# A change to a kernel

A Trainium2 kernel in raw Bass. Each change is traced through the code before it is run; then its result is given, and at the end why.

## The inputs

From the reference program:

~~~python
kernel_name = 'mk_gnn_preln_d1_gnn_r8_429d09'
_drawn_inputs = setup_inputs
def setup_inputs(seed: int=0):
    np.random.seed(seed)
    _w = jnp.asarray
    def _rec_inputs():
        import jax
        import jax.numpy as jnp
        _gk = jax.random.key(seed)
        x = -8.776e-05 + 1 * jax.random.normal(jax.random.fold_in(_gk, 1), (6250, 256), jnp.float32)
        _s = jax.random.randint(jax.random.fold_in(_gk, 2), (100000,), 0, 6250, jnp.int32)
        _d = jax.random.randint(jax.random.fold_in(_gk, 3), (100000,), 0, 6250, jnp.int32)
        _loop = jnp.arange(6250, dtype=jnp.int32)
        src = jnp.concatenate([_s, _d, _loop])
        dst = jnp.concatenate([_d, _s, _loop])
        _o = jnp.argsort(dst, stable=True)
        src = src[_o]
        dst = dst[_o]
        edge_type_8 = jax.random.randint(jax.random.fold_in(_gk, 12), (206250,), 0, 8, jnp.int32)
        return (x, src, dst, edge_type_8)
    x, src, dst, edge_type_8 = _rec_inputs()
    def _L0_gnn_setup():
        import jax, jax.numpy as jnp
        import numpy as np
        N_NODES = 2500
        N_EDGES = 80000
        D = 256
        N_RELS = 8
        N_BASES = 4
        LN_EPS = 1e-05
        key = jax.random.key(seed)
        ks = jax.random.split(key, 8)
        node_feats = jax.random.normal(ks[0], (N_NODES, D), dtype=jnp.float32)
        src = jax.random.randint(ks[1], (N_EDGES,), 0, N_NODES, dtype=jnp.int32)
        dst = jax.random.randint(ks[2], (N_EDGES,), 0, N_NODES, dtype=jnp.int32)
        edge_types = jax.random.randint(ks[3], (N_EDGES,), 0, N_RELS, dtype=jnp.int32)
        basis = jax.random.normal(ks[4], (N_BASES, D, D), dtype=jnp.float32) * (1.0 / np.sqrt(D))
        comp = jax.random.normal(ks[5], (N_RELS, N_BASES), dtype=jnp.float32) * (1.0 / np.sqrt(N_BASES))
        loop_w = jax.random.normal(ks[6], (D, D), dtype=jnp.float32) * (1.0 / np.sqrt(D))
        h_bias = jnp.zeros((D,), dtype=jnp.float32)
        ln_gamma = jnp.ones((D,), dtype=jnp.float32)
        ln_beta = jnp.zeros((D,), dtype=jnp.float32)
        return {'node_feats': node_feats, 'src': src, 'dst': dst, 'edge_types': edge_types, 'basis': basis, 'comp': comp, 'loop_w': loop_w, 'h_bias': h_bias, 'ln_gamma': ln_gamma, 'ln_beta': ln_beta}
    _L0_gnn_all = _L0_gnn_setup()
    _L0_gnn_in = {k: v for k, v in _L0_gnn_all.items() if k in ('basis', 'comp', 'loop_w', 'h_bias', 'ln_gamma', 'ln_beta')}
    del _L0_gnn_all
    return {'x': x, 'src': src, 'dst': dst, 'edge_type_8': edge_type_8, 'L0_gnn_basis': _L0_gnn_in['basis'], 'L0_gnn_comp': _L0_gnn_in['comp'], 'L0_gnn_loop_w': _L0_gnn_in['loop_w'], 'L0_gnn_h_bias': _L0_gnn_in['h_bias'], 'L0_gnn_ln_gamma': _L0_gnn_in['ln_gamma'], 'L0_gnn_ln_beta': _L0_gnn_in['ln_beta']}
def setup_inputs(seed=0):
    import zlib
    import numpy as np
    out = dict(_drawn_inputs(seed))
    spreads = {'L0_gnn_h_bias': (0.0, 0.567), 'L0_gnn_ln_gamma': (1.0, 0.2), 'L0_gnn_ln_beta': (0.0, 0.1)}
    factors = {}
    for name, (base, spread) in spreads.items():
        noise = np.random.default_rng([zlib.crc32(name.encode()), seed]).standard_normal(out[name].shape)
        drawn = base * np.exp(spread * noise) if base else spread * noise
        out[name] = jnp.asarray(drawn.astype(out[name].dtype))
    for name, factor in factors.items():
        out[name] = (out[name] * factor).astype(out[name].dtype)
    return out
~~~

## The kernel

This version passes the check below. Parts that the changes do not touch are left out, as marked.

~~~python
from contextlib import ExitStack
import numpy as np
import concourse.bass as bass
from concourse import mybir
F32 = mybir.dt.float32
I32 = mybir.dt.int32
U8 = mybir.dt.uint8
ALU = mybir.AluOpType
ACT = mybir.ActivationFunctionType
AX = mybir.AxisListType.X
P = 128
EPS = 1e-5
def build_rgcn(nc, x, src, dst, etype, basis, comp, loop_w, h_bias, ln_gamma, ln_beta, out):
    N, D = x.shape
    E = src.shape[0]
    NB = basis.shape[0]
    NR = comp.shape[0]
    HALVES = D // P
    KB = HALVES * NB
    GT = 6
    SG = 11
    WIN = 32
    STEP = 2 * P
    ST = SG * GT
    NG = -(-E // (GT * P))
    NT = NG * GT
    S_LAST = N // STEP
    LAST_G = NG - S_LAST * SG
    LAST_T = -(-E // P) - (NG - 1) * GT
    assert 0 < LAST_G <= SG and ST <= P
    AW = 2 * STEP + 2 * WIN
    SETTLED = 4
    SETTLED_LAST = 1
    APART = 2
    assert SETTLED_LAST == 1 and LAST_G > 3
    COL0 = 3
    BUILD = COL0 - 1
    SP_TILE = (8, GT - 1)
    COL_TILES = ((7, GT - 2), (7, GT - 1), (9, GT - 1), (10, GT - 2), (10, GT - 1))
    OFF_POOL = (SP_TILE,) + COL_TILES
    ROW_B = 4 * D
    LOADS = 32
    CHUNKS = P // LOADS
    DVE_TILES, ACT_TILES = (0, 3), (1, 2, 4)
    DVE_STEPS = tuple((n,) for n in range(8))
    DVE_CHUNKS = [(i, c) for i in DVE_TILES for c in range(CHUNKS)]
    ACT_CHUNKS = [(i, c) for i in ACT_TILES for c in range(CHUNKS)]
    TURNS = ((6, (0, 1)), (8, (2,)), (10, (3, 4)))
    NEV = len(TURNS)
    NCT = len(COL_TILES)
    FUSE = 3
    NDC, NAC = len(DVE_CHUNKS), len(ACT_CHUNKS)
    assert sorted(i for _, tiles in TURNS for i in tiles) == list(range(NCT))
    OFF = 16
    STAGES = 5
    GS = 9
    BACK = 6
    BLOCKS = -(-N // P)
    BATCH = 10
    assert LAST_G < SG and COL0 < S_LAST - 1 and GS + 2 == SG
    EB = -(-NT // P)
    FULL_T, REST_E = E // P, E % P
    MAIN_T = (FULL_T // P) * P
    REST_T = FULL_T - MAIN_T
    ROWS = N // P
    REST_N = N - ROWS * P
    CR = 6
    NCHUNK = ROWS // CR
    XS = 6
    assert ROWS % CR == 0 and NCHUNK > XS
    NPAIR = N // STEP
    assert N - NPAIR * STEP == REST_N
    AGG_ROWS = -(-(N + P) // P) * P
    DB = NB * D
    h_table = nc.dram_tensor("h_table", [N, D], F32, kind="Internal").ap()
    row_table = nc.dram_tensor("row_table", [S_LAST, P], I32, kind="Internal").ap()
    agg_table = nc.dram_tensor("agg_table", [AGG_ROWS, DB], F32, kind="Internal").ap()
    ctx = ExitStack()
    with ctx:
        def sb(name, shape, dt=F32):
            return ctx.enter_context(nc.sbuf_tensor(name, shape, dt))
        def ps(name, shape):
            return ctx.enter_context(nc.psum_tensor(name, shape, F32))
        def sem(name):
            return ctx.enter_context(nc.semaphore(name))
        ident = sb("ident", [P, P])
        ones = sb("ones", [P, P])
        below = sb("below", [P, P])
        NW = (S_LAST + 1) * SG
        early = sb("early", [P, 5 * NW])
        iota_i = early[:, 0:NW].bitcast(I32)
        iota_win = sb("iota_win", [P, WIN])
        iota_rel = sb("iota_rel", [P, NR])
        waste_i = sb("waste_i", [P, 1], I32)
        waste = sb("waste", [P, 1])
        step_base = early[:, NW:2 * NW]
        least = early[:, 2 * NW:3 * NW].rearrange("p (s j) -> p s j", j=SG)
        basis_sb = sb("basis_sb", [P, NB, HALVES, D])
        loop_sb = sb("loop_sb", [P, HALVES, D])
        comp_sb = sb("comp_sb", [P, NR, NB])
        bias_sb = sb("bias_sb", [P, D])
        gamma_sb = sb("gamma_sb", [P, D])
        beta_sb = sb("beta_sb", [P, D])
        acc = sb("acc", [P, KB, AW])
        typ_comp_mem = sb("typ_comp", [P, ST * NB * NR])
        acc_mem = acc[:, :, :].rearrange("p c n -> p (c n)")
        assert 2 * EB * P <= KB * AW
        rawf = [m.rearrange("p (b e) -> p b e", e=P) for m in (
            acc_mem[:, 0:EB * P], acc_mem[:, EB * P:2 * EB * P], typ_comp_mem[:, 0:EB * P])]
        raw = [m.bitcast(I32) for m in rawf]
        srcT = sb("srcT", [P, EB * P])
        dstT = sb("dstT", [P, EB * P])
        typT = sb("typT", [P, EB * P])
        dloc = sb("dloc", [P, NG, GT])
        room = early[:, 3 * NW:3 * NW + NG]
        offs = early[:, 4 * NW:4 * NW + NG]
        offs_i = sb("offs_i", [1, (S_LAST + 1) * OFF], I32)
        lim = sb("lim", [P, 4])
        okay = sb("okay", [P, 4])
        flag_i = sb("flag_i", [1, 1], I32)
        hT_mem = sb("hT", [P, HALVES * N])
        hT = hT_mem[:, :].rearrange("p (h n) -> p h n", n=N)
        xc = [hT_mem[:, i * CR * D:(i + 1) * CR * D].rearrange("p (r d) -> p r d", d=D) for i in range(XS)]
        late = XS * CR * D
        gath_late = hT_mem[:, late:late + (SG - GS) * GT * D].rearrange("p (j t d) -> p j t d", t=GT, d=D)
        assert late + (SG - GS) * GT * D <= HALVES * N
        gT = [early[:, i * D:(i + 1) * D].rearrange("p (h e) -> p h e", h=HALVES) for i in range(len(COL_TILES))]
        stage_h = [early[:, i * D:(i + 1) * D] for i in range(STAGES)]
        assert max(STAGES, len(COL_TILES)) * D <= 5 * NW
        col_act = dstT[0:1, 0:NAC * LOADS].bitcast(I32)
        assert (NAC + NDC) * LOADS <= EB * P
        xr = sb("xr", [REST_N, D])
        col_dve = dstT[0:1, NAC * LOADS:(NAC + NDC) * LOADS].bitcast(I32)
        bn = sb("bn", [P, CR, 6])
        mv = [sb(f"mv{i}", [P, CR, 2]) for i in range(2)]
        eps_sb = sb("eps_sb", [P, 1])
        rstd = [sb(f"rstd{i}", [P, CR]) for i in range(XS)]
        nmr = [sb(f"nmr{i}", [P, CR]) for i in range(XS)]
        bn_g = sb("bn_g", [P, GT, 6])
        mv_g = [sb(f"mv_g{i}", [P, GT, 2]) for i in range(2)]
        RS = 3
        rstd_g = [sb(f"rstd_g{i}", [P, GT]) for i in range(RS)]
        nmr_g = [sb(f"nmr_g{i}", [P, GT]) for i in range(RS)]
        src_now = sb("src_now", [P, ST], I32)
        row_at = sb("row_at", [S_LAST, P], I32)
        row_now = sb("row_now", [1, P], I32)
        gath = sb("gath", [P, GS, GT, D])
        gath_b = gath[:, :, :, :].bitcast(U8)
        h_bytes = h_table.rearrange("n d -> (n d)").bitcast(U8)
        typ_is = sb("typ_is", [P, ST, NR])
        typ_comp = typ_comp_mem[:, :].rearrange("p (t b r) -> p t b r", b=NB, r=NR)
        here = sb("here", [P, GT, WIN])
        MS = 3
        M = sb("M", [P, MS, GT, NB, WIN])
        SLOTS = range(3)
        REST = 2
        PAIR = ((0, P), (1, P))
        LAST_TILES = PAIR + ((REST, REST_N),)
        x_nt = [sb(f"x_nt{q}", [P, D]) for q in SLOTS]
        h_nt = [sb(f"h_nt{q}", [P, D]) for q in SLOTS]
        hT_nt = [sb(f"hT_nt{q}", [P, HALVES, P]) for q in SLOTS]
        z_nt = [sb(f"z_nt{q}", [P, D]) for q in SLOTS]
        bn_nt = [sb(f"bn_nt{q}", [P, 6]) for q in SLOTS]
        mv_nt = [sb(f"mv_nt{q}", [P, 2]) for q in SLOTS]
        rstd_nt = [sb(f"rstd_nt{q}", [P, 1]) for q in SLOTS]
        nmr_nt = [sb(f"nmr_nt{q}", [P, 1]) for q in SLOTS]
        y_nt = [sb(f"y_nt{q}", [P, D]) for q in SLOTS]
        g_src = src_now[:, 0:1]
        g_dst_i = src_now[:, 1:2]
        g_dst = sb("g_dst", [P, 1])
        g_first = sb("g_first", [P, 2])
        g_coef = sb("g_coef", [P, NB])
        g_tc = typ_comp[:, 0, :, :]
        g_ti = typ_is[:, 0, :]
        g_rows = gath[:, 0, 0, :]
        g_wide = gath[:, 1, 0, 0:P]
        g_same = gath[:, 1, 1, 0:P]
        g_prev = gath[:, 1, 2, 0:P]
        g_M = gath[:, 2, 0:2, :].rearrange("p t (a e) -> p (t a) e", a=2)
        g_sums = gath[:, 3, 0:NB, :].rearrange("p t d -> p (t d)")
        g_zero = gath[:, 4, 0:NB, :].rearrange("p t d -> p (t d)")
        agg_nt = [gath[:, 5 + q, 0:NB, :].rearrange("p t d -> p (t d)") for q in SLOTS]
        aggT_nt = [hT_mem[:, q * DB:(q + 1) * DB] for q in SLOTS]
        p_sum = [ps(f"p_sum{i}", [P, 512]) for i in range(MS)]
        p_out = [ps(f"p_out{q}", [P, 512]) for q in SLOTS]
        p_wide = ps("p_wide", [P, 1024])
        w_gamma, w_beta = p_wide[:, 0:D], p_wide[:, D:2 * D]
        at = 512
        w_coef = p_wide[:, at:at + ST * NB].rearrange("p (t b) -> p t b", b=NB)
        at += ST * NB
        w_win = p_wide[:, at:at + WIN]
        at += WIN
        w_rel = p_wide[:, at:at + NR]
        at += NR
        w_comp = p_wide[:, at:at + NR * NB].rearrange("p (b r) -> p b r", r=NR)
        at += NR * NB
# ... lines 197 to 227 left out
        s_row = sem("s_row")
        s_hld = [sem(f"s_hld{i}") for i in range(STAGES)]
        s_hTp = sem("s_hTp")
        s_hTe = sem("s_hTe")
# ... lines 232 to 258 left out
        g_clear = sem("g_clear")
        g_staged = sem("g_staged")
        g_gath = sem("g_gath")
        g_wid = sem("g_wid")
        g_tr = sem("g_tr")
        g_mk = sem("g_mk")
        g_mm = sem("g_mm")
        g_copied = sem("g_copied")
        g_added = sem("g_added")
        g_ld = [sem(f"g_ld{q}") for q in SLOTS]
        g_aT = sem("g_aT")
        g_aTc = sem("g_aTc")
        block = ctx.enter_context(nc.Block())
        def hold(eng, semaphore, value):
            eng.wait_ge(semaphore, value)
            eng.sem_inc(held, 1)
        def tiles_in(groups, j):
            return LAST_T if groups < SG and j == groups - 1 else GT
        def pool_tiles(s, j):
            if isinstance(s, int) and s == S_LAST:
                return tiles_in(LAST_G, j) if j < LAST_G else 0
            if isinstance(s, int) and s < COL0:
                return GT
            return GT - len([1 for jr, _ in OFF_POOL if j == jr])
        def gathered(s, j):
            if isinstance(s, int):
                return 16 * sum(pool_tiles(k, j) for k in range(s + 1))
            upto = 16 * sum(pool_tiles(k, j) for k in range(COL0 + 1))
            return (s - COL0) * (16 * pool_tiles(COL0, j)) + upto
        def with_columns(s):
            return not isinstance(s, int) or COL0 <= s < S_LAST
        def rows_at(s, j):
            if j < GS:
                return gath[:, j, :, :]
            if isinstance(s, int) and s == 0:
                return gath_late[:, j - GS, :, :]
            return gath[:, j - BACK, :, :]
        def block_rows(k):
            return min(P, N - k * P)
        def block_bank(k):
            return p_out[REST] if k % 2 == 0 else p_out[1]
        def batch_of(j):
            return range(j * BATCH, min(BLOCKS, (j + 1) * BATCH))
        def last_of(q):
            return 0 if q == REST else S_LAST - 1
        def first_rows_in(eng):
            for j in range(SG):
                eng.wait_ge(s_gath[j], 16 * GT)
        def bn_steps(i):
            return 0 if i == 0 else 4 * i - 2
        pads = (0, N - 1, NR)
        x_rows = x[0:ROWS * P, :].rearrange("(p r) d -> p r d", p=P)
        h_rows = h_table[0:ROWS * P, :].rearrange("(p r) d -> p r d", p=P)
        SRC, DST, TYP = range(3)
        PARTS = ((SRC, 0, 1), (DST, 0, EB), (SRC, 1, EB), (TYP, 0, EB))
        G_BATCH = 4
        batches = [(part, n, b, min(G_BATCH, b1 - b)) for part, (n, b0, b1) in enumerate(PARTS)
                   for b in range(b0, b1, G_BATCH)]
        ends = [max(i for i, batch in enumerate(batches) if batch[0] == part) for part in range(len(PARTS))]
        listT = (srcT, dstT, typT)
        def tr_bank(i):
            return (p_wide[:, 0:512], p_wide[:, 512:1024], p_sum[0][:, :], p_sum[1][:, :])[i % 4]
        def sp_load_nt(sp, q, row, rows):
            sp.dma_start(x_nt[q][0:rows, :], x[bass.ds(row, rows), :]).then_inc(s_ld[q], 16)
            sp.dma_start(h_nt[q][0:rows, :], h_table[bass.ds(row, rows), :]).then_inc(s_ld[q], 16)
        def sp_store_nt(sp, q, k, row, rows):
            sp.wait_ge(s_res[q], k + 1)
            sp.dma_start(out[bass.ds(row, rows), :], y_nt[q][0:rows, :]).then_inc(s_out[q], 16)
        def sp_node_tiles(sp, k, row, tiles, sums=None):
            for i, (q, rows) in enumerate(tiles):
                if sums is not None:
                    sums(q, row + i * P, rows)
                sp_load_nt(sp, q, row + i * P, rows)
            for i, (q, rows) in enumerate(tiles):
                sp_store_nt(sp, q, k, row + i * P, rows)
            for q, rows in tiles:
                hold(sp, s_out[q], k * 16 + 16)
        @block.sync
        def _(sp):
            def load_list(n, a, b0):
                sp.dma_start(raw[n][:, b0:MAIN_T // P, :],
                             a[b0 * P * P:MAIN_T * P].rearrange("(b t e) -> t b e", t=P, e=P)).then_inc(s_raw[n], 16)
                sp.wait_ge(s_pad, n + 1)
                if REST_T:
                    sp.dma_start(raw[n][0:REST_T, EB - 1, :],
                                 a[MAIN_T * P:FULL_T * P].rearrange("(t e) -> t e", e=P)).then_inc(s_raw[n], 16)
                if REST_E:
                    sp.dma_start(raw[n][REST_T:REST_T + 1, EB - 1, 0:REST_E],
                                 a[FULL_T * P:E].rearrange("(t e) -> t e", t=1)).then_inc(s_raw[n], 16)
            def load_x(c):
                if c >= XS:
                    sp.wait_ge(s_hd[c % XS], 16 * (c // XS))
                sp.dma_start(xc[c % XS][:, :, :], x_rows[:, c * CR:(c + 1) * CR, :]).then_inc(s_x[c % XS], 16)
            sp.dma_start(raw[SRC][:, 0, :], src[0:P * P].rearrange("(t e) -> t e", e=P)).then_inc(s_src0, 16)
            sp.dma_start(xr[:, :], x[ROWS * P:N, :]).then_inc(s_xr, 16)
            load_x(0)
            load_list(DST, dst, 0)
            load_x(1)
            load_x(2)
            load_list(SRC, src, 1)
            load_list(TYP, etype, 0)
            sp.dma_start(comp_sb[:, :, :].rearrange("p r b -> p (r b)"),
                         comp.rearrange("r b -> (r b)").partition_broadcast(P)).then_inc(s_comp, 16)
            sp.dma_start(row_at[:, :], src[0:S_LAST * ST * P].rearrange("(s t e) -> s t e", t=ST, e=P)[
                :, SP_TILE[0] * GT + SP_TILE[1], :]).then_inc(s_rsrc, 16)
            for c in range(3, NCHUNK):
                load_x(c)
            for to, what in ((basis_sb[:, :, :, :], basis.rearrange("b (h p) o -> p b h o", p=P)),
                             (loop_sb[:, :, :], loop_w.rearrange("(h p) o -> p h o", p=P)),
                             (bias_sb[:, :], h_bias.partition_broadcast(P)),
                             (gamma_sb[:, :], ln_gamma.partition_broadcast(P)),
                             (beta_sb[:, :], ln_beta.partition_broadcast(P))):
                sp.dma_start(to, what).then_inc(s_par, 16)
            sp.wait_ge(s_rscale, 1)
            sp.dma_start(row_table[:, :], row_at[:, :]).then_inc(s_rtab, 16)
            sp.wait_ge(s_flag, 1)
            windows = sp.value_load(flag_i[0:1, 0:1], min_val=0, max_val=1)
            for i in range(XS):
                sp.wait_ge(s_hd[i], 16 * len(range(i, NCHUNK, XS)))
            sp.wait_ge(s_hr, 16)
            def list_rows(s):
                sp.dma_start(row_now[0:1, :], row_table[bass.ds(s, 1), :]).then_inc(s_rnow, 16)
            def edges(s, tile, e0, n):
                j, t = tile
                at = s * (ST * P) + ((j * GT + t) * P + e0)
                return src[bass.ds(at, n)].rearrange("(a e) -> a e", a=1)
            def list_columns(s):
                for n, i in enumerate(DVE_TILES):
                    sp.dma_start(col_dve[0:1, n * P:(n + 1) * P], edges(s, COL_TILES[i], 0, P)).then_inc(s_colsd, 16)
                for n, i in enumerate(ACT_TILES):
                    sp.dma_start(col_act[0:1, n * P:(n + 1) * P], edges(s, COL_TILES[i], 0, P)).then_inc(s_colsa, 16)
            def fetch_rows(s):
                hold(sp, s_rnow, (s - COL0) * 16 + 16)
                j, t = SP_TILE
                for p0 in range(0, P, LOADS):
                    _, at = nc.values_load_multi_w_load_instructions(
                        row_now[0:1, p0:p0 + LOADS], engines=[mybir.EngineType.SP], min_val=0,
                        max_val=(N - 1) * ROW_B,
                        skip_runtime_bounds_check_because="the copy that uses it checks its own bounds")
                    for i in range(LOADS):
                        p = p0 + i
                        sp.dma_start(gath_b[p:p + 1, j, t, :],
                                     h_bytes[bass.ds(at[i], ROW_B)].rearrange("(a e) -> a e", a=1)
                                     ).then_inc(s_row, 16)
            def load_block(k):
                if k >= STAGES:
                    sp.wait_ge(s_hTp, k - STAGES + 1)
                rows = block_rows(k)
                sp.dma_start(stage_h[k % STAGES][0:rows, :], h_table[k * P:k * P + rows, :]).then_inc(s_hld[k % STAGES], 16)
            with sp.If(windows):
                for q, rows in PAIR:
                    sp_load_nt(sp, q, q * P, rows)
                sp_load_nt(sp, REST, NPAIR * STEP, REST_N)
                sp.wait_ge(s_rtab, 16)
                def store_and_load(s):
                    for q, rows in PAIR:
                        sp_store_nt(sp, q, s - 1, s * STEP - STEP + q * P, rows)
                        sp_load_nt(sp, q, s * STEP + q * P, rows)
                for s in range(1, COL0):
                    for k in range(BLOCKS):
                        if s == (BUILD - 1 if k < STAGES else BUILD):
                            load_block(k)
                    store_and_load(s)
                with nc.Fori(COL0, S_LAST, engines=[mybir.EngineType.SP], hint_back_edge=True) as s:
                    list_columns(s)
                    list_rows(s)
                    hold(sp, s_agg, s * SG - SG + (SP_TILE[0] + 1))
                    fetch_rows(s)
                    store_and_load(s)
                for q, rows in PAIR:
                    sp_store_nt(sp, q, S_LAST - 1, (S_LAST - 1) * STEP + q * P, rows)
                sp_store_nt(sp, REST, 0, NPAIR * STEP, REST_N)
            with sp.Else():
                sp.wait_ge(g_zeroed, 1)
                sp.dma_start(agg_table.rearrange("(j p) c -> p j c", p=P),
                             g_zero.unsqueeze(1).to_broadcast([P, AGG_ROWS // P, DB])).then_inc(g_clear, 16)
                sp.wait_ge(g_added, 16 * NT)
                def load_sums(q, row, rows):
                    sp.dma_start(agg_nt[q][0:rows, :], agg_table[bass.ds(row, rows), :]).then_inc(g_ld[q], 16)
                with sp.Fori(0, NPAIR) as i:
                    sp_node_tiles(sp, i, i * STEP, PAIR, load_sums)
                sp_node_tiles(sp, 0, NPAIR * STEP, ((REST, REST_N),), load_sums)
            sp.wait_ge(s_out[0], 16 * NPAIR)
            sp.wait_ge(s_out[1], 16 * NPAIR)
            sp.wait_ge(s_out[REST], 16)
        @block.gpsimd
        def _(pool):
            pool.memset(ident[:, :], 0.0).then_inc(s_const, 1)
            pool.memset(ones[:, :], 1.0).then_inc(s_const, 1)
            pool.wait_ge(s_const, 2)
            pool.affine_select(out=ident[:, :], in_=ident[:, :], compare_op=ALU.not_equal, fill=1.0,
                               base=0, pattern=[[-1, P]], channel_multiplier=1).then_inc(s_const, 1)
            pool.memset(eps_sb[:, :], EPS).then_inc(s_eps, 1)
            for n in (DST, SRC, TYP):
                pool.memset(raw[n][:, EB - 1, :], pads[n]).then_inc(s_pad, 1)
            pool.affine_select(out=below[:, :], in_=ones[:, :], compare_op=ALU.is_gt, fill=0.0,
                               base=0, pattern=[[-1, P]], channel_multiplier=1)
            pool.iota(iota_i[:, 0:WIN], pattern=[[1, WIN]], base=0, channel_multiplier=0)
            pool.iota(waste_i[:, :], pattern=[[0, 1]], base=N, channel_multiplier=1).then_inc(s_const, 1)
            pool.wait_ge(s_const, 4)
            pool.tensor_copy(iota_win[:, :], iota_i[:, 0:WIN])
            pool.tensor_copy(iota_rel[:, :], iota_i[:, 0:NR])
            pool.tensor_copy(waste[:, :], waste_i[:, :]).then_inc(s_const, 1)
            pool.wait_ge(s_const, 5)
            pool.iota(iota_i[:, :], pattern=[[-STEP, S_LAST + 1], [0, SG]], base=STEP, channel_multiplier=0)
            pool.memset(least[:, :, 0:SETTLED_LAST], 0.0)
            pool.memset(least[:, 0:S_LAST, SETTLED_LAST:SETTLED], 0.0)
            pool.memset(least[:, S_LAST, SETTLED_LAST:SG], float(STEP))
            pool.memset(least[:, 0:S_LAST, SETTLED:SG], float(STEP)).then_inc(s_const, 1)
            def gather(table, to, index, semaphore):
                pool.indirect_dma_start(to, None, table,
                                        bass.IndirectOffsetOnAxis(ap=index, axis=0)).then_inc(semaphore, 16)
            pool.wait_ge(s_stage, 2)
            for j in range(SG):
                for t in range(GT):
                    gather(x, rows_at(0, j)[:, t, :], src_now[:, j * GT + t:j * GT + t + 1], s_gath[j])
            pool.wait_ge(s_flag, 1)
            windows = pool.value_load(flag_i[0:1, 0:1], min_val=0, max_val=1)
            for i in range(XS):
                pool.wait_ge(s_hd[i], 16 * len(range(i, NCHUNK, XS)))
            pool.wait_ge(s_hr, 16)
            def superstep(s, groups):
                for j in range(groups):
                    if j >= GS:
                        hold(pool, s_agg, s * SG + (j - BACK + 1))
                    elif j + BACK in range(GS, SG) and not (isinstance(s, int) and s == 1):
                        hold(pool, s_agg, (s - 1) * SG + (j + BACK + 1))
                    else:
                        hold(pool, s_agg, (s - 1) * SG + (j + 1))
                    if j == 0 or j == GT:
                        hold(pool, s_stage, s * 2 + (1 if j == 0 else 2))
                    for t in range(pool_tiles(s, j)):
                        rows = REST_E if groups < SG and j == groups - 1 and t == LAST_T - 1 and REST_E else P
                        c = j * GT + t
                        gather(h_table, rows_at(s, j)[0:rows, t, :], src_now[0:rows, c:c + 1], s_gath[j])
            with pool.If(windows):
                for s in range(1, COL0):
                    superstep(s, SG)
                with nc.Fori(COL0, S_LAST, engines=[mybir.EngineType.Pool], hint_back_edge=True) as s:
                    superstep(s, SG)
                superstep(S_LAST, LAST_G)
            with pool.Else():
                first_rows_in(pool)
                pool.wait_ge(g_clear, 16)
                with pool.Fori(0, NT) as k:
                    hold(pool, g_staged, k + 1)
                    gather(h_table, g_rows, g_src, g_gath)
                    hold(pool, g_copied, k + 1)
                    pool.indirect_dma_start(
                        agg_table, bass.IndirectOffsetOnAxis(ap=g_dst_i, axis=0), g_sums, None,
                        compute_op=ALU.add).then_inc(g_added, 16)
        def pe_transpose_h(pe, q, k, rows):
            hold(pe, s_ld[q], (k + 1) * 32)
            for half in range(HALVES):
                last = nc.tensor.transpose(p_out[q][:, D + half * P:D + half * P + rows],
                                           h_nt[q][0:rows, half * P:(half + 1) * P], ident[0:rows, 0:rows])
            last.then_inc(s_hT[q], 1)
        def pe_node_tile_h(pe, q, k, rows):
            hold(pe, s_hTc[q], k + 1)
            nc.tensor.matmul(p_out[q][0:rows, 0:D], ones[0:1, 0:rows], bias_sb[0:1, :], start=True, stop=False)
            for half in range(HALVES):
                nc.tensor.matmul(p_out[q][0:rows, 0:D], hT_nt[q][:, half, 0:rows], loop_sb[:, half, :],
                                 start=False, stop=False)
        def pe_node_tile_sums(pe, q, rows, sums):
            for half in range(HALVES):
                for b in range(NB):
                    last = nc.tensor.matmul(p_out[q][0:rows, 0:D], sums(half, b), basis_sb[:, b, half, :],
                                            start=False, stop=(half == HALVES - 1 and b == NB - 1))
            last.then_inc(s_mm[q], 1)
        @block.tensor
        def _(pe):
            pe.wait_ge(s_const, 3)
            for i, (part, n, b0, nb) in enumerate(batches):
                pe.wait_ge(s_flt, part + 1)
                if i == 4:
                    pe.wait_ge(s_trc0, 1)
                if i > 4:
                    pe.wait_ge(s_trc, i - 4)
                for b in range(nb):
                    last = nc.tensor.transpose(tr_bank(i)[:, b * P:(b + 1) * P], rawf[n][:, b0 + b, :], ident[:, :])
                last.then_inc(s_tr, 1)
                if i == ends[1] + 1:
                    pe.wait_ge(s_trc, ends[1])
                    nc.tensor.matmul(p_out[REST][:, 0:NG], ones[0:1, :],
                                     dstT[0:1, 0:NT].rearrange("p (g t) -> p g t", t=GT)[:, :, 0],
                                     start=True, stop=True).then_inc(s_first, 1)
                if i == ends[2]:
                    pe.wait_ge(s_chk, 7)
                    nc.tensor.matmul(p_out[0][0:1, 0:1], okay[:, 0:1], ones[:, 0:1], start=True, stop=True).then_inc(s_cnt, 1)
            pe.wait_ge(s_flag, 1)
            windows = pe.value_load(flag_i[0:1, 0:1], min_val=0, max_val=1)
            pe.wait_ge(s_par, 16 * 5)
            def acc_tile(at, rows):
                return lambda half, b: acc[:, half * NB + b, at:at + rows]
            def group(s, j, groups):
                g = s * SG + j
                tiles = tiles_in(groups, j)
                if isinstance(s, int) and s == 0:
                    pe.wait_ge(s_rows, j + 1)
                else:
                    hold(pe, s_gath[j], gathered(s, j))
                    if with_columns(s) and j == SP_TILE[0]:
                        hold(pe, s_row, (s - COL0) * (16 * P) + 16 * P)
                    for n, (_, tiles_n) in enumerate(TURNS):
                        if with_columns(s) and j == COL_TILES[tiles_n[0]][0]:
                            hold(pe, s_ev, (s - COL0) * NEV + (n + 1))
                free = g - 1 if j < 2 else g - 2
                if not (isinstance(s, int) and s == 0 and j < MS):
                    hold(pe, s_flush, free)
                pe.wait_ge(s_M, g + 1)
                for half in range(HALVES):
                    for t in range(tiles):
                        last = nc.tensor.matmul(p_sum[j % MS][:, half * P:(half + 1) * P],
                                                rows_at(s, j)[:, t, half * P:(half + 1) * P],
                                                M[:, j % MS, t, :, :].rearrange("p b w -> p (b w)"),
                                                start=(t == 0), stop=(t == tiles - 1))
                last.then_inc(s_agg, 1)
            def turn_blocks(blocks):
                for k in blocks:
                    rows = block_rows(k)
                    pe.wait_ge(s_hld[k % STAGES], 16 * (k // STAGES + 1))
                    if k >= 2:
                        pe.wait_ge(s_hTe, k - 1)
                    for half in range(HALVES):
                        last = nc.tensor.transpose(block_bank(k)[:, half * P:half * P + rows],
                                                   stage_h[k % STAGES][0:rows, half * P:(half + 1) * P], ident[0:rows, 0:rows])
                    last.then_inc(s_hTp, 1)
            def turn_columns(i, place):
                for half in range(HALVES):
                    at = place * D + half * P
                    last = nc.tensor.transpose(p_out[REST][:, at:at + P], gT[i][:, half, :], ident[:, :])
                last.then_inc(s_tp, 1)
            def turn_before(s, j):
                for n, (at, tiles) in enumerate(TURNS):
                    if j == at:
                        for i in tiles:
                            if i in DVE_TILES:
                                hold(pe, s_cold, (s - COL0) * NDC + CHUNKS * (DVE_TILES.index(i) + 1))
                            else:
                                hold(pe, s_cola, (s - COL0) * NAC + CHUNKS * (ACT_TILES.index(i) + 1))
                        if n:
                            hold(pe, s_ev, (s - COL0) * NEV + n)
                        for place, i in enumerate(tiles):
                            turn_columns(i, place)
            def superstep(s, groups):
                first = isinstance(s, int) and s == 0
                for j in range(groups):
                    if isinstance(s, int) and s == BUILD:
                        if j == 0:
                            pe.wait_ge(s_res[1], BUILD - 1)
                        turn_blocks(batch_of(j))
                    if with_columns(s):
                        turn_before(s, j)
                    group(s, j, groups)
                    if groups < SG and j == 0:
                        for q, rows in LAST_TILES:
                            pe_transpose_h(pe, q, last_of(q), rows)
                    for q in range(0 if first or groups < SG else 2):
                        if j == (SETTLED + q * APART - 1 if isinstance(s, int) else 1):
                            pe_transpose_h(pe, q, s - 1, P)
                        if j == SETTLED + q * APART:
# ... lines 620 to 628 left out
            with pe.If(windows):
                superstep(0, SG)
                for s in range(1, COL0):
                    superstep(s, SG)
                with nc.Fori(COL0, S_LAST, engines=[mybir.EngineType.PE], hint_back_edge=True) as s:
                    superstep(s, SG)
                superstep(S_LAST, LAST_G)
# ... lines 636 to 647 left out
                def node_tile(q, k, n, rows):
                    pe_transpose_h(pe, q, k, rows)
                    hold(pe, g_ld[q], k * 16 + 16)
                    for c in range(KB):
                        last = nc.tensor.transpose(p_wide[:, c * P:c * P + rows],
                                                   agg_nt[q][0:rows, c * P:(c + 1) * P], ident[0:rows, 0:rows])
                    last.then_inc(g_aT, 1)
                    hold(pe, g_aTc, n + 1)
                    pe_node_tile_h(pe, q, k, rows)
                    pe_node_tile_sums(pe, q, rows, lambda half, b: aggT_nt[q][
                        :, (b * HALVES + half) * P:(b * HALVES + half) * P + rows])
# ... lines 659 to 663 left out
        def act_copy_h(act, q, k, rows):
            act.wait_ge(s_hT[q], k + 1)
            nc.scalar.copy(hT_nt[q][:, :, 0:rows],
                           p_out[q][:, D:2 * D].rearrange("p (h r) -> p h r", h=HALVES)[:, :, 0:rows]
                           ).then_inc(s_hTc[q], 1)
        def act_gelu(act, q, k, rows):
            act.wait_ge(s_z[q], k * 2 + 1)
            nc.scalar.activation(z_nt[q][0:rows, :], z_nt[q][0:rows, :], ACT.Gelu).then_inc(s_gelu[q], 1)
        def act_std(act, q, k, rows):
            act.wait_ge(s_nrm[q], k * 5 + 2)
            nc.scalar.activation(rstd_nt[q][0:rows, :], mv_nt[q][0:rows, 1:2], ACT.Sqrt,
                                 bias=eps_sb[0:rows, :]).then_inc(s_nrm[q], 1)
        def act_affine(act, q, k, rows, stored=False):
            if stored:
                act.wait_ge(s_out[q], k * 16)
            act.wait_ge(s_nrm[q], k * 5 + 5)
            nc.scalar.activation(y_nt[q][0:rows, :], z_nt[q][0:rows, :], ACT.Identity,
                                 bias=nmr_nt[q][0:rows, :], scale=rstd_nt[q][0:rows, :]).then_inc(s_aff[q], 1)
        @block.scalar
        def _(act):
            def relu_chunk(buf, rows, r, slot, done):
                for i in range(r):
                    last = nc.scalar.activation(buf[0:rows, i, :], buf[0:rows, i, :], ACT.Relu,
                                                bias=nmr[slot][0:rows, i:i + 1], scale=rstd[slot][0:rows, i:i + 1])
                last.then_inc(s_h, 1)
                act.wait_ge(s_h, done)
            def as_float(part):
                n, b0, b1 = PARTS[part]
                if part == 0:
                    act.wait_ge(s_src0, 16)
                else:
                    act.wait_ge(s_raw[n], 16 * (1 + bool(REST_T) + bool(REST_E)))
                nc.scalar.copy(rawf[n][:, b0:b1, :], raw[n][:, b0:b1, :]).then_inc(s_flt, 1)
            def std_chunk(i):
                rows, r = (REST_N, 1) if i == 0 else (P, CR)
                act.wait_ge(s_bn, bn_steps(i) + 2)
                nc.scalar.activation(rstd[(i - 1) % XS][0:rows, 0:r], mv[i % 2][0:rows, 0:r, 1], ACT.Sqrt,
                                     bias=eps_sb[0:rows, :]).then_inc(s_std, 1)
# ... lines 702 to 707 left out
            for i in range(NCHUNK + 1):
                if i < NCHUNK:
                    std_chunk(i + 1)
                    act.wait_ge(s_bn, bn_steps(i + 1) + 4)
                else:
                    act.wait_ge(s_bn, bn_steps(i) + 6)
                if i == 0:
                    relu_chunk(xr[:, :].rearrange("p (r d) -> p r d", r=1), REST_N, 1, XS - 1, 1)
                    act.dma_start(h_table[ROWS * P:N, :], xr[:, :]).then_inc(s_hr, 16)
                else:
                    slot = (i - 1) % XS
                    relu_chunk(xc[slot], P, CR, slot, i + 1)
# ... lines 720 to 722 left out
            def std_group(j):
                if j >= RS:
                    act.wait_ge(s_rows, j - RS + 1)
                act.wait_ge(s_bn_g, bn_steps(j) + 2)
                nc.scalar.activation(rstd_g[j % RS][:, :], mv_g[j % 2][:, :, 1], ACT.Sqrt,
                                     bias=eps_sb[:, :]).then_inc(s_std_g, 1)
# ... lines 729 to 735 left out
            def stage(s, j0, j1):
                c0, n = j0 * GT, (j1 - j0) * GT
                nc.scalar.copy(src_now[:, c0:c0 + n], srcT[:, bass.ds(s * ST + c0, n)]).then_inc(s_stage, 1)
            def shift(s):
                if not (isinstance(s, int) and s == 0):
                    hold(act, s_mm[0], s)
                    hold(act, s_mm[1], s)
                act.wait_ge(s_flush, s * SG + SG)
                nc.scalar.copy(acc[:, :, 0:STEP], acc[:, :, STEP:2 * STEP]).then_inc(s_shift, 1)
                act.wait_ge(s_shift, s * 3 + 4)
                nc.scalar.copy(acc[:, :, STEP:AW - STEP], acc[:, :, 2 * STEP:AW]).then_inc(s_shift, 1)
                act.wait_ge(s_shift, s * 3 + 5)
                nc.scalar.activation(acc[:, :, AW - STEP:AW],
                                     ones[:, 0:1].unsqueeze(2).to_broadcast([P, KB, STEP]),
                                     ACT.Copy, scale=0.0).then_inc(s_shift, 1)
            def keep_blocks():
                for k in range(BLOCKS):
                    rows = block_rows(k)
                    act.wait_ge(s_hTp, k + 1)
                    nc.scalar.copy(hT[:, :, k * P:k * P + rows],
                                   block_bank(k)[:, 0:D].rearrange("p (h r) -> p h r", h=HALVES)[:, :, 0:rows]
                                   ).then_inc(s_hTe, 1)
            def copy_columns(s, first, last):
                if first == 0:
                    hold(act, s_colsa, (s - COL0) * (16 * len(ACT_TILES)) + 16 * len(ACT_TILES))
                for n in range(first, last):
                    i, c = ACT_CHUNKS[n]
# ... lines 763 to 772 left out
            def stage_half(s, j0, j1, after):
                for j in range(j0, j1):
                    hold(act, s_gath[j], gathered(s, j))
                if after > j0:
                    stage(s + 1, j0, min(j1, after))
            def plain_superstep(s):
                if s == BUILD:
                    for i in range(XS):
                        act.wait_ge(s_hd[i], 16 * len(range(i, NCHUNK, XS)))
# ... lines 782 to 809 left out
            def first_superstep():
# ... lines 811 to 813 left out
                for j in range(SG):
                    if j + 1 < SG:
                        if j:
                            std_group(j + 1)
                        act.wait_ge(s_bn_g, bn_steps(j + 1) + 4)
                    else:
                        act.wait_ge(s_bn_g, bn_steps(j) + 6)
                    for t in range(GT):
# ... lines 822 to 829 left out
            with act.If(windows):
                first_superstep()
                shift(0)
                for s in range(1, COL0):
                    plain_superstep(s)
                with nc.Fori(COL0, S_LAST - 1, engines=[mybir.EngineType.Activation], hint_back_edge=True) as s:
                    superstep(s, SG)
                superstep(S_LAST - 1, LAST_G)
# ... lines 838 to 852 left out
                def node_tile(q, k, n, rows):
                    act_copy_h(act, q, k, rows)
                    act.wait_ge(g_aT, n + 1)
                    nc.scalar.copy(aggT_nt[q].rearrange("p (c r) -> p c r", c=KB)[:, :, 0:rows],
                                   p_wide[:, :].rearrange("p (c r) -> p c r", c=KB)[:, :, 0:rows]).then_inc(g_aTc, 1)
                    act_gelu(act, q, k, rows)
                    act_std(act, q, k, rows)
                    act_affine(act, q, k, rows)
# ... lines 861 to 864 left out
        def dve_sum(dve, q, k, rows, beta):
            hold(dve, s_ld[q], k * 32 + 32)
            dve.wait_ge(s_mm[q], k + 1)
            nc.vector.tensor_tensor(z_nt[q][0:rows, :], p_out[q][0:rows, 0:D], h_nt[q][0:rows, :],
                                    ALU.add).then_inc(s_z[q], 1)
            nc.vector.tensor_tensor(p_out[q][0:rows, D:2 * D], x_nt[q][0:rows, :], beta[0:rows, :],
                                    ALU.add).then_inc(s_z[q], 1)
        def dve_norm(dve, q, k, rows):
            dve.wait_ge(s_gelu[q], k + 1)
            nc.vector.bn_stats(bn_nt[q][0:rows, :], z_nt[q][0:rows, :]).then_inc(s_nrm[q], 1)
            hold(dve, s_nrm[q], k * 5 + 1)
            nc.vector.bn_aggr(mv_nt[q][0:rows, :], bn_nt[q][0:rows, :]).then_inc(s_nrm[q], 1)
            dve.wait_ge(s_nrm[q], k * 5 + 3)
            nc.vector.reciprocal(rstd_nt[q][0:rows, :], rstd_nt[q][0:rows, :]).then_inc(s_nrm[q], 1)
            dve.wait_ge(s_nrm[q], k * 5 + 4)
            nc.vector.scalar_tensor_tensor(out=nmr_nt[q][0:rows, :], in0=mv_nt[q][0:rows, 0:1], scalar=-1.0,
                                           in1=rstd_nt[q][0:rows, :], op0=ALU.mult, op1=ALU.mult
                                           ).then_inc(s_nrm[q], 1)
        def dve_result(dve, q, k, rows, gamma):
            y = y_nt[q][0:rows, :]
            dve.wait_ge(s_aff[q], k * 2 + 1)
            nc.vector.tensor_tensor(y, y, gamma[0:rows, :], ALU.mult).then_inc(s_aff[q], 1)
            hold(dve, s_z[q], k * 2 + 2)
            dve.wait_ge(s_aff[q], k * 2 + 2)
            nc.vector.tensor_tensor(y, y, p_out[q][0:rows, D:2 * D], ALU.add).then_inc(s_res[q], 1)
        @block.vector
        def _(dve):
            def statistics(i, steps, bn, mv, rows, r, data):
                if i:
                    dve.wait_ge(steps, bn_steps(i))
                for n in range(r):
                    last = nc.vector.bn_stats(bn[0:rows, n, :], data[0:rows, n, :])
                last.then_inc(steps, 1)
                dve.wait_ge(steps, bn_steps(i) + 1)
                for n in range(r):
                    last = nc.vector.bn_aggr(mv[i % 2][0:rows, n, :], bn[0:rows, n, :])
                last.then_inc(steps, 1)
            def scales(i, steps, done, std, inv, nmr, mv, rows, r):
                dve.wait_ge(std, i + 1)
                nc.vector.reciprocal(inv[0:rows, 0:r], inv[0:rows, 0:r]).then_inc(steps, 1)
                dve.wait_ge(steps, done + 1)
                nc.vector.scalar_tensor_tensor(out=nmr[0:rows, 0:r], in0=mv[i % 2][0:rows, 0:r, 0], scalar=-1.0,
                                               in1=inv[0:rows, 0:r], op0=ALU.mult, op1=ALU.mult).then_inc(steps, 1)
            def scale_chunk(i, done):
                rows, r = (REST_N, 1) if i == 0 else (P, CR)
                slot = (i - 1) % XS
                scales(i, s_bn, done, s_std, rstd[slot], nmr[slot], mv, rows, r)
            def copy_batches(first, last):
                for i in range(first, last + 1):
                    part, n, b0, nb = batches[i]
                    dve.wait_ge(s_tr, i + 1)
                    nc.vector.tensor_copy(listT[n][:, b0 * P:(b0 + nb) * P],
                                          tr_bank(i)[:, 0:nb * P]).then_inc(s_trc, 1)
# ... lines 918 to 938 left out
            def make_M(s, j):
# ... lines 940 to 949 left out
                if not (isinstance(s, int) and s == 0 and j < MS):
                    hold(dve, s_agg, g - 1 if j < 2 else g - 2)
                dve.wait_ge(s_here, g + 1)
                nc.vector.tensor_tensor(M[:, j % MS, :, :, :],
# ... lines 954 to 956 left out
            def row_statistics(j):
                dve.wait_ge(s_gath[j], 16 * GT)
                statistics(j, s_bn_g, bn_g, mv_g, P, GT, rows_at(0, j))
            def row_scales(j, done):
                scales(j, s_bn_g, done, s_std_g, rstd_g[j % RS], nmr_g[j % RS], mv_g, P, GT)
            def find_windows():
# ... lines 963 to 976 left out
                nc.vector.tensor_reduce(lim[:, 0:1], flat, AX, ALU.min)
                nc.vector.tensor_reduce(lim[:, 1:2], flat, AX, ALU.max)
                nc.vector.tensor_reduce(lim[:, 2:3], room[:, :], AX, ALU.min)
                nc.vector.tensor_reduce(lim[:, 3:4], offs[:, :], AX, ALU.max).then_inc(s_chk, 1)
                dve.wait_ge(s_chk, 3)
                nc.vector.tensor_scalar(okay[:, 0:1], lim[:, 0:1], 0.0, None, ALU.is_ge)
# ... lines 983 to 988 left out
            def set_flag():
                dve.wait_ge(s_cnt, 1)
                nc.vector.tensor_scalar(flag_i[:, :], p_out[0][0:1, 0:1], float(P), None, ALU.is_ge).then_inc(s_flag, 1)
            def scale_rows():
                dve.wait_ge(s_rsrc, 16)
                nc.vector.tensor_scalar(row_at[:, :], row_at[:, :], float(ROW_B), None, ALU.mult).then_inc(s_rscale, 1)
# ... lines 995 to 1029 left out
            def flush(s, j, off):
                g = s * SG + j
                if j == 0:
                    hold(dve, s_shift, s * 3 + 3)
                if not (isinstance(s, int) and s == 0 and j == 0):
                    hold(dve, s_flush, g)
                dve.wait_ge(s_agg, g + 1)
                window = acc[:, :, bass.ds(off, WIN)]
                nc.vector.tensor_tensor(window, window,
                                        p_sum[j % MS][:, 0:KB * WIN].rearrange("p (c w) -> p c w", c=KB),
                                        ALU.add).then_inc(s_flush, 1)
            def load_list(s, n):
                if n == 0:
                    hold(dve, s_colsd, (s - COL0) * (16 * len(DVE_TILES)) + 16 * len(DVE_TILES))
                _, at = nc.values_load_multi_w_load_instructions(
                    col_dve[0:1, n * LOADS:(n + 1) * LOADS], engines=[mybir.EngineType.DVE], min_val=0, max_val=N - 1,
                    skip_runtime_bounds_check_because="the copy that uses it checks its own bounds")
                return at
            def copy_columns(n, at):
                i, c = DVE_CHUNKS[n]
                for k in range(LOADS):
                    if k % FUSE == 0:
                        for a in at[k:k + FUSE]:
                            dve.lower_ap(hT[:, :, bass.ds(a, 1)])
                    e = c * LOADS + k
                    last = nc.vector.tensor_tensor(gT[i][:, :, e:e + 1], hT[:, :, bass.ds(at[k], 1)],
                                                   w_ones.unsqueeze(2), ALU.mult)
                last.then_inc(s_cold, 1)
            def keep_rows(s, j):
                for n, (at, tiles) in enumerate(TURNS):
                    if j == at:
                        hold(dve, s_tp, (s - COL0) * NCT + sum(len(t) for _, t in TURNS[:n + 1]))
                        g, t = COL_TILES[tiles[0]]
                        nc.vector.tensor_copy(rows_at(s, g)[:, t:t + len(tiles), :].rearrange("p t d -> p (t d)"),
                                              p_out[REST][:, 0:len(tiles) * D]).then_inc(s_ev, 1)
            def superstep(s, groups):
# ... lines 1066 to 1070 left out
                for j in range(groups):
                    if with_columns(s):
                        keep_rows(s, j)
                    if first and 0 < j:
                        if j + 2 < SG:
                            row_statistics(j + 2)
                        if j + 1 < SG:
                            row_scales(j + 1, bn_steps(min(j + 2, SG - 1)) + (2 if j + 2 < SG else 4))
                        flush(s, j - 1, off[j - 1])
                    if j + 2 < groups:
# ... lines 1081 to 1083 left out
                    if first and j == SG - 1:
                        make_M(s + 1, 0)
                        flush(s, j, off[j])
                    chunks = DVE_STEPS[j] if with_columns(s) and j < len(DVE_STEPS) else ()
                    listed = load_list(s, chunks[0]) if chunks else None
                    if chunks and j == 0:
                        copy_columns(chunks[0], listed)
# ... lines 1091 to 1094 left out
                    if groups == SG and j == SG - 1:
                        make_M(s + 1, 1)
                    for q in range(0 if first or groups < SG else 2):
                        if j == SETTLED + q * APART + 1:
                            dve_sum(dve, q, s - 1, P, w_beta)
# ... lines 1100 to 1103 left out
                    if chunks and j:
                        copy_columns(chunks[0], listed)
                    for n in chunks[1:] if listed is not None else ():
                        copy_columns(n, load_list(s, n))
                    if groups < SG and j in (1, 2):
# ... lines 1109 to 1111 left out
            with dve.If(windows):
                superstep(0, SG)
                for s in range(1, COL0):
                    superstep(s, SG)
                dve.wait_ge(s_hTe, BLOCKS)
                with nc.Fori(COL0, S_LAST, engines=[mybir.EngineType.DVE], hint_back_edge=True) as s:
                    superstep(s, SG)
                superstep(S_LAST, LAST_G)
# ... lines 1120 to 1122 left out
            with dve.Else():
                first_rows_in(dve)
                nc.vector.memset(g_zero, 0.0).then_inc(g_zeroed, 1)
                with dve.Fori(0, NT) as k:
# ... lines 1127 to 1141 left out
                    dve.wait_ge(g_mk, k * 9 + 5)
                    nc.vector.tensor_reduce(g_first[:, 0:1], g_prev, AX, ALU.max)
                    nc.vector.tensor_tensor(g_first[:, 1:2], waste[:, :], g_dst[:, :], ALU.subtract).then_inc(g_mk, 1)
                    dve.wait_ge(g_mk, k * 9 + 6)
# ... lines 1146 to 1152 left out
                def node_tile(q, k, rows):
                    dve_sum(dve, q, k, rows, beta_sb)
                    dve_norm(dve, q, k, rows)
                    dve_result(dve, q, k, rows, gamma_sb)
# ... lines 1157 to 1160 left out
_INS = ["x", "src", "dst", "edge_type_8", "L0_gnn_basis", "L0_gnn_comp", "L0_gnn_loop_w", "L0_gnn_h_bias",
        "L0_gnn_ln_gamma", "L0_gnn_ln_beta"]
def kernel(**inputs):
# ... lines 1164 to 1169 left out
    for name in _INS:
        a = _np.ascontiguousarray(inputs[name])
        arrays[f"in_{name}"] = a
        args.append(nc.dram_tensor(f"in_{name}", a.shape, _mybir.dt.from_np(a.dtype), kind="ExternalInput").ap())
    shape = inputs["x"].shape
    args.append(nc.dram_tensor("out_0", shape, _mybir.dt.from_np(_np.dtype("float32")), kind="ExternalOutput").ap())
# ... lines 1176 to 1179 left out
~~~

## The check

Each version is built for the chip and then run in the instruction-level simulator with its race detector on. The run must end, and the outputs must be finite and agree with the reference within bounds. A version can fail by a data race, a semaphore race, a deadlock, NaN or inf, wrong values, a read of memory that it has not written, or a refusal by the build. The simulator fills memory that was never written with NaN and refuses most reads of bytes that still belong to an earlier tile.

## Change 1, to the kernel above

~~~diff
--- before.py
+++ after.py
@@ -33,7 +33,7 @@
     SETTLED_LAST = 1
     APART = 2
     assert SETTLED_LAST == 1 and LAST_G > 3
-    COL0 = 3
+    COL0 = 2
     BUILD = COL0 - 1
     SP_TILE = (8, GT - 1)
     COL_TILES = ((7, GT - 2), (7, GT - 1), (9, GT - 1), (10, GT - 2), (10, GT - 1))
@@ -416,7 +416,7 @@
                         sp_load_nt(sp, q, s * STEP + q * P, rows)
                 for s in range(1, COL0):
                     for k in range(BLOCKS):
-                        if s == (BUILD - 1 if k < STAGES else BUILD):
+                        if s == (max(1, BUILD - 1) if k < STAGES else BUILD):
                             load_block(k)
                     store_and_load(s)
                 with nc.Fori(COL0, S_LAST, engines=[mybir.EngineType.SP], hint_back_edge=True) as s:
~~~

### Trace

1. Hunk 1: `COL0` goes from 3 to 2, so `BUILD = COL0 - 1` goes from 2 to 1. This touches the Fori starts on five engines, `with_columns`, `pool_tiles`, `gathered`, all the `(s - COL0)` counts, and the superstep that fills `hT` through `stage_h` (in `early`), `p_out[1]` and `p_out[REST]`. Hunk 2: the `load_block` test uses `max(1, BUILD - 1)`.

2. Sizes: N=6250 and STEP=256, so S_LAST=24, SG=11, BLOCKS=49, STAGES=5. The assert `COL0 < S_LAST - 1` reads 2 < 23 and holds. In the static loop s is now only 1; Fori covers 2..23, and 2..22 on Activation.

3. Are all blocks loaded once? At s=1, k<5 tests `s == 1` and k>=5 tests `s == 1`, so k=0..48 go out in order. Without `max`, k<5 would test against 0 and never load. That question closes on the second hunk.

4. Does SP hang? `load_block(k)` waits `s_hTp >= k-4`; k=48 needs 44. PE turns 10 blocks before each of groups (1,0)..(1,3) and 9 before (1,4), so it reaches 44 inside j=4. Before that PE needs from SP, besides the block loads themselves, `s_ld[0] >= 32` for `pe_transpose_h(pe, 0, 0, P)` at j=3, and `sp_load_nt` ahead of the loop issued it. `store_and_load(1)` comes after the blocks, and its loads are first needed at s=2, j=1. No cycle on SP.

5. PE guard: `pe.wait_ge(s_res[1], BUILD - 1)` is now a wait for 0. Is `p_out[1]` in use? Tile q=1 of k=0 is first transposed at s=1, j = 4+2-1 = 5, after the last blocks at j=4. No node result exists in that bank earlier in the printed lines. `p_out[REST]` held the `s_first` product, used ahead of the flag that PE waits on; its reader in find_windows is left out.

6. Block banks against the tile at j=5: block 48 waits only `s_hTe >= 47`, so the copies of 47 and 48 may be running. At j=4 the q=0 node tile needs `hold(pe, s_hTc[q], k + 1)`, incremented by `act_copy_h`. Its position behind `keep_blocks` is in omitted lines of plain_superstep; PE's call is in omitted lines of PE's superstep. The printed j conditions are the same relative to BUILD, so this dependency does not depend on the new number.

7. `hT` shares bytes with `xc` and `gath_late` (9216..12287). It is now overwritten one superstep after its s=0 use. `xc`: ACT waits all `s_hd` when `s == BUILD`. `gath_late`: its last readers are groups (0,9) and (0,10). ACT runs `shift(0)` first, which waits `s_flush >= 11`; flush 10 waits `s_agg >= 11`, which the last matmul increments. DVE statistics are earlier still. The overwrite is ordered.

8. `early`: blocks 0..4 are written at the same point as before, after SP's `s_flag` wait; k>=5 waits for its slot's transpose. `gT` reuses these bytes at s=2: DVE waits `s_hTe >= 49` before its Fori, and ACT's `keep_blocks` waited `s_hTp >= 49`. Both closed.

9. Does ACT reach `keep_blocks`? It follows shift(0), and DVE reaches flush(0,10) using only PE progress from superstep 0. PE may issue blocks 0 and 1 at once and wait at 2 for `s_hTe >= 1`. Flush(1,0) wants `s_shift >= 6`, which shift(0) reaches. No cycle is visible.

10. Counts at s=2: for j=8, `gathered` gives 16*(6+6+5)=272, and Pool issues 6, 6, 5. `s_row` wants 2048 = 16*128, and `s_ev` 1..3. At s=23, `(23-2)*2048+2048` equals 22 trips. For S_LAST the explicit sum uses the same `pool_tiles`.

11. Row buffers at s=2: `fetch_rows(2)` holds `s_agg >= 2*11-11+9 = 20`, so group (1,8), including its Pool-written tile 5, is finished. Pool at j=3 holds 11+10=21, so group (1,9) is finished with `gath[3]`. `keep_rows` at j=6 waits for `s_tp` issued after group (1,7). Closed.

12. Column lists overwrite row 0 of `dstT` at s=2. SP has by then waited `s_res[1] >= 1`, after DVE's superstep 0. `row_table[s]` has rows 0..23, and 2 is valid. PE's symbolic h transpose at s=2, j=1 wants `s_ld[q] >= 64`, loaded after result 0 was stored, so the D:2D half has been read.

13. Left-out lines in plain_superstep, superstep and first_superstep could name superstep 2 literally; nothing printed does. The riskiest new access is `hT` overwriting `gath_late` at s=1, closed by `act.wait_ge(s_flush, s * SG + SG)`; the weakened `s_res[1]` wait guards nothing yet. The forecast is a pass.

Verdict before the run: it passes the check (chance of passing: 86 in 100).

### Result

The version passed the check. It also gave the right result on a Trainium2 chip.

## Why change 1 passed

A near version deadlocked:

~~~text
DeadlockException: Deadlock detected!
simulate(): machine quiescent with 25 timeline(s) still parked — deadlock:
  core 0 I-112: parked on SemWait { wait: SyncWait { sync_type: semaphore, id: 157, ant_name: Some("s_hTp"), wait_mode: sem_ge_imm, wait_value: Some(1), wait_reg: None }, receive_overhead_ns: 0 }
  core 0 I-1177: parked on SemWait { wait: SyncWait { sync_type: semaphore, id: 172, ant_name: Some("s_agg"), wait_mode: sem_ge_imm, wait_value: Some(15), wait_reg: None }, receive_overhead_ns: 8 }
[cut]
~~~

From that version to this one:

~~~diff
--- before.py
+++ after.py
@@ -417,5 +417,5 @@
                 for s in range(1, COL0):
                     for k in range(BLOCKS):
-                        if s == (BUILD - 1 if k < STAGES else BUILD):
+                        if s == (max(1, BUILD - 1) if k < STAGES else BUILD):
                             load_block(k)
                     store_and_load(s)
~~~

With `COL0 = 2`, `BUILD` is 1 and the static loop `for s in range(1, COL0)` runs only for s=1. All 49 blocks must be loaded there. The old test gives `BUILD - 1 = 0` for k below `STAGES`, a superstep that SP's loop never visits, so blocks 0 to 4 would not be loaded. `max(1, BUILD - 1)` sends k=0..4 to s=1, ahead of k=5..48.

The near version lacks that `max`. Its first load is k=5, which waits in `sp.wait_ge(s_hTp, k - STAGES + 1)` for 1. The message shows I-112 parked on `s_hTp` with wait value 1; that matches this wait, and ACT's `act.wait_ge(s_hTp, k + 1)` at k=0 has the same value, so which engine I-112 belongs to is only likely. PE raises `s_hTp` only after `pe.wait_ge(s_hld[k % STAGES], 16 * (k // STAGES + 1))`, and for k=0 nothing loads. PE never reaches group (1,0), so `s_agg` stays at 11, and the park on `s_agg` for 15 follows. The rule comes from the code: each block PE turns needs one load by SP.

The early rewrite of `hT` is kept after superstep 0 by `act.wait_ge(s_flush, s * SG + SG)` in `shift(0)`.

The trace in hindsight. The forecast was right. Step 3 decided it: it ran the changed test at s=1 and named the never-loaded blocks that the near version shows. Recounted and sound are 49 blocks, `s_hTp` 44 for k=48, `gathered` 272 at j=8, `s_agg` 20 and 21, and 2048 per trip on `s_row`. Steps 6, 7, 8 and 9 lean on the left-out body of plain_superstep for where `keep_blocks` and the calls stand; step 5 leans on find_windows for the reader of `p_out[REST]`. The passing run settles for its simulated schedule that nothing there races or hangs, and the chip result was right as well.

To carry over. When a constant that sets both a static loop's range and a test inside it is lowered, run the test over every trip and check that each producer step still falls in a visited trip, in the order its consumer waits for.
